# A change to a kernel

A Trainium2 kernel in raw Bass. Each change is traced through the code before it is run; then its result is given, and at the end why.

## The inputs

From the reference program:

~~~python
kernel_name = 'mk_perceiver_d2_seqx_r8_e969d4'
~~~

The reference program's inputs, by name, type and shape:

~~~text
x: float32 [16, 64, 256]
ctx_512: float32 [16, 128, 64]
L0_xattn_Wq: float32 [2048, 256]
L0_xattn_w_kc_q: float32 [16, 128, 192]
L0_xattn_w_kc_kv: float32 [16, 128, 64]
L0_xattn_W_qr: float32 [16, 192, 64]
L0_xattn_W_kr: float32 [16, 64, 64]
L0_xattn_Wo: float32 [256, 2048]
L0_attn_Wq: float32 [256, 256]
L0_attn_Wk: float32 [256, 256]
L0_attn_Wv: float32 [256, 256]
L0_attn_Wo: float32 [256, 256]
L0_ffn_SU_ug: float32 [256]
L0_ffn_SU_dp: float32 [1024]
L0_ffn_Wscale_ug: float32 [2048]
L0_ffn_Wscale_dp: float32 [256]
L0_ffn_W_up: float32 [1024, 256]
L0_ffn_W_gate: float32 [1024, 256]
L0_ffn_W_down: float32 [256, 1024]
L1_xattn_Wq: float32 [256, 256]
L1_xattn_Wkv_expand: float32 [512, 64]
L1_xattn_Wout: float32 [256, 256]
L1_attn_W_qkv: float32 [8192, 256]
L1_attn_W_z: float32 [4096, 256]
L1_attn_W_a: float32 [32, 256]
L1_attn_W_b: float32 [32, 256]
L1_attn_conv_w: float32 [8192, 4]
L1_attn_A_log: float32 [32]
L1_attn_dt_bias: float32 [32]
L1_attn_norm_w: float32 [128]
L1_attn_W_out: float32 [256, 4096]
L1_ffn_gate_w: float32 [32, 256]
L1_ffn_Wg: float32 [32, 96, 256]
L1_ffn_Wu: float32 [32, 96, 256]
L1_ffn_Wd: float32 [32, 256, 96]
~~~

## The kernel

This version passes the check below. Parts that the changes do not touch are left out, as marked.

~~~python
import numpy as np
import concourse.bass as bass
from concourse import mybir
from contextlib import ExitStack
F32 = mybir.dt.float32
ALU = mybir.AluOpType
ACT = mybir.ActivationFunctionType
AX = mybir.AxisListType
P = 128
B, S, D = 16, 64, 256
TILES = B * S // P
DC = D // P
L, DCTX = 128, 64
H0, K0, CQ, R0 = 16, 128, 192, 64
HQ = CQ // 2
NH, HD = 16, 16
PAIRS = NH // 2
INTER = 1024
IC = INTER // P
HK, HV, DK = 16, 32, 128
NE, TOPK, EI = 32, 8, 96
MC = NE * EI // P
MB = NE * EI // 512
SUB = 16
BIG = 1e30
def shape_constants():
    cols, at = [], {}
    def put(name, a):
        a = np.asarray(a, np.float32)
        full = np.zeros((P, a.shape[1]), np.float32)
        full[:a.shape[0]] = a
        at[name] = (sum(c.shape[1] for c in cols), a.shape[1])
        cols.append(full)
    def rope(length, dim):
        inv = (np.float32(1.0) / np.float32(10000.0) ** (np.arange(0, dim, 2, dtype=np.float32) / np.float32(dim))).astype(np.float32)
        f = np.arange(length, dtype=np.float32)[:, None] * inv[None, :]
        return np.repeat(np.sin(f), 2, axis=-1), np.repeat(np.cos(f), 2, axis=-1)
    i, j = np.arange(P)[:, None], np.arange(P)[None, :]
    t, s = np.arange(P)[:, None] % S, np.arange(S)[None, :]
    put("ident", i == j)
    put("after", (i > j) & (i // S == j // S))
    had = np.array([[(-1.0) ** bin(a & b).count("1") for b in range(P)] for a in range(P)])
    put("had", had)
    put("nhad", -had)
    put("tril", t >= s)
    put("upper", t <= s)
    put("eye16", np.tile(np.eye(SUB).reshape(1, -1), (P, 1)))
    put("neg", np.where(t >= s, 0.0, -BIG))
    put("eye", t == s)
    put("rows", np.concatenate([t // SUB == 1, t // SUB == 3, t // (2 * SUB) == 1], axis=1))
    put("head", np.arange(P)[:, None] // HD == np.arange(P // HD)[None, :])
# ... lines 52 to 59 stand in the diff
    put("sink", sk)
    put("coskT", ck.T)
    put("sinkT", sk.T)
    return np.concatenate(cols, axis=1), at
CONSTS, CONST_AT = shape_constants()
def build(nc, d, out):
    root = ExitStack()
    with root:
        def sb(ctx, name, shape):
            return ctx.enter_context(nc.sbuf_tensor(name, shape, F32))
        def semaphores(ctx, names, phase=""):
            made = {n: nc.alloc_semaphore(phase + n) for n in names.split()}
            def retire():
                nc.clear_and_free_semaphores(list(made.values()))
                nc.all_engine_barrier()
            ctx.callback(retire)
            return made
        X = sb(root, "X", [P, TILES, D])
        con = sb(root, "con", [P, CONSTS.shape[1]])
        HT = sb(root, "HT", [P, DC, B * S])
        bn = sb(root, "bn", [P, 4, 6])
        mv = sb(root, "mv", [P, 4, 2])
        ve = sb(root, "ve", [P, 4, 1])
        rstd = sb(root, "rstd", [P, 4, 1])
        hn = sb(root, "hn", [P, 4, D])
        carrier = sb(root, "carrier", [P, 1])
        PS = root.enter_context(nc.psum_tensor("PS", [P, 8, 512], F32))
        def C(name, rows=P):
            o, n = CONST_AT[name]
            return con[0:rows, o:o + n]
        def over(ap, n):
            return ap.unsqueeze(1).broadcast_to([ap.shape[0], n, ap.shape[1]])
        def each(ap, n):
            return ap.unsqueeze(2).broadcast_to([ap.shape[0], ap.shape[1], n])
        def norm_stats(v, i, p, stats, n):
            v.bn_stats(bn[:, p, :], X[:, bass.ds(i * 2 + p, 1), :]).then_inc(stats, 1)
            v.wait_ge(stats, n * 4 + 1)
            v.memset(carrier[:, :], 0.0)
            v.bn_aggr(mv[:, p, :], bn[:, p, :]).then_inc(stats, 1)
            v.wait_ge(stats, n * 4 + 2)
            v.tensor_scalar(ve[:, p, :], mv[:, p, 1:2], 1e-5, None, ALU.add).then_inc(stats, 1)
        def norm_root(g, n, p, stats, rooted):
            g.wait_ge(stats, n * 4 + 3)
            g.tensor_tensor(rstd[:, p, :], ve[:, p, :], C("mhalf")[:, 0:1], ALU.pow).then_inc(rooted, 1)
        def norm_apply(v, i, p, stats, rooted, turned, n):
            v.wait_ge(turned, n + 1)
            v.wait_ge(rooted, n + 1)
            v.tensor_scalar(hn[:, p, :], X[:, bass.ds(i * 2 + p, 1), :], mv[:, p, 0:1], rstd[:, p, :],
                            ALU.subtract, ALU.mult).then_inc(stats, 1)
        def norm_turn(pe, n, p, bank, stats, turned):
            pe.wait_ge(stats, n * 4 + 4)
            for c in range(DC):
                mm = pe.transpose(PS[:, bank, c * P:(c + 1) * P], hn[:, p, c * P:(c + 1) * P], C("ident"))
            mm.then_inc(turned, 1)
        def hT_psum(bank):
            return PS[:, bank, 0:D].rearrange("p (c n) -> p c n", c=DC)
        mid = root.enter_context(ExitStack())
        kvr = sb(mid, "kvr", [P, B, DCTX])
        kvT = sb(mid, "kvT", [DCTX, B, L])
# ... lines 119 to 325 stand in the diff
        phase4(nc, d, sb, semaphores, C, over, each, X, PS, carrier, norm_stats, norm_root, norm_apply, norm_turn, hT_psum)
        with ExitStack() as ctx:
            s = semaphores(ctx, "stored")
            with nc.Block() as block:
                @block.sync
# ... lines 331 to 336 stand in the diff
                "out res stats root turned hT fh fhs ug th fy")
    with ExitStack() as ctx:
        aw, xw, xkv, ug, dn, wsd, su, sud = weights
        b1 = sb(ctx, "b1", [P, SLOTS, 2048])
        b2 = sb(ctx, "b2", [P, SLOTS, 2048])
        hT = sb(ctx, "hT", [P, SLOTS, DC, P])
        qT = sb(ctx, "qT", [P, SLOTS, DC, P])
        oT = sb(ctx, "oT", [P, SLOTS, DC, P])
        vb = sb(ctx, "vb", [P, SLOTS, 2 * PAIRS, 2, HD])
        mx = sb(ctx, "mx", [P, SLOTS, 16])
        rs = sb(ctx, "rs", [P, SLOTS, 16])
        s = semaphores(ctx, "f_prep f_scale f_pe f_act vzero "
                       + " ".join(f"{n}{p}" for n in PER_SLOT.split() for p in range(SLOTS)), "p2_")
        def at(t):
            return t % SLOTS, t // SLOTS
        def queries(p, b):
            return b1[0:DCTX, p, b * 1024:(b + 1) * 1024].rearrange("p (g n) -> p g n", n=P)
# ... lines 354 to 357 left out
        def ctxT(p):
            return b2[:, p, 0:1024].rearrange("p (g n) -> p g n", n=P)
        def keys(p, c, b):
            o = (c * 2 + b) * 512
            return b1[:, p, o:o + 512]
# ... lines 363 to 373 left out
        with nc.Block() as block:
            @block.sync
            def _(sp):
                def load(t):
                    p, n = at(t)
                    if n:
                        sp.wait_ge(s[f"sc{p}"], n * 4)
                    sp.dma_start(b1[0:DCTX, p, :], TTd[:, 2 * t:2 * t + 2, :, :].rearrange("p b h s -> p (b h s)")).then_inc(s[f"tt{p}"], 16)
                load(0); load(1); load(2); load(3); load(4); load(5); load(6); load(7)
            @block.tensor
            def _(pe):
# ... lines 385 to 388 left out
                def score_x(t, b):
                    p, n = at(t)
                    if b == 0:
                        pe.wait_ge(s[f"tt{p}"], n * 16 + 16)
                        if n:
                            pe.wait_ge(s[f"hT{p}"], n * 4)
# ... lines 395 to 412 left out
                def context(t):
                    p, n = at(t)
                    pe.wait_ge(s[f"pt{p}"], n * 4 + 2)
                    for b in range(2):
# ... lines 417 to 419 left out
                        mm.then_inc(s[f"cx{p}"], 1)
# ... lines 421 to 426 left out
                def turn(t, q):
                    p, n = at(t)
                    pe.wait_ge(s[f"stats{p}"], (n * 4 + q) * 4 + 4)
                    for c in range(DC):
                        mm = pe.transpose(PS[:, 2 * p + TURN_BANK[q], c * P:(c + 1) * P], hn[:, p, c * P:(c + 1) * P], C("ident"))
                    mm.then_inc(s[f"turned{p}"], 1)
                def project(t, a):
                    p, n = at(t)
                    wq = aw[:, :, 0:D] if a == 0 else xw[:, :, 0:D]
                    pe.wait_ge(s[f"hT{p}"], n * 4 + 2 * a + 1)
# ... lines 437 to 487 left out
                def hadamard(t):
                    p, n = at(t)
                    pe.wait_ge(s[f"hT{p}"], n * 4 + 2)
# ... lines 491 to 495 left out
                def up_gate(t, b):
# ... lines 497 to 507 left out
                    mm.then_inc(s[f"ug{p}"], 1)
# ... lines 509 to 544 left out
            def _(a):
                def keep_fold():
                    a.wait_ge(s["f_pe"], 1)
                    a.activation(b2[:, 2, :], PS[:, 4:8, :].rearrange("p k n -> p (k n)"), ACT.Copy).then_inc(s["f_act"], 1)
# ... lines 549 to 562 left out
                def keep_hT(t, q):
# ... lines 564 to 628 left out
            def _(g):
# ... lines 630 to 644 left out
                def root(t, q):
                    p, n = at(t)
                    g.wait_ge(s[f"stats{p}"], (n * 4 + q) * 4 + 3)
                    g.tensor_tensor(rstd[:, p, :], ve[:, p, :], C("mhalf")[:, 0:1], ALU.pow).then_inc(s[f"root{p}"], 1)
# ... lines 649 to 658 left out
            def _(v):
# ... lines 660 to 770 left out
def phase3(nc, d, sb, semaphores, C, over, each, X, HT, PS, carrier):
    TK = B * S
    with ExitStack() as ctx:
        ga = sb(ctx, "ga", [P, TILES, 2 * HV])
        with ExitStack() as c2:
# ... lines 776 to 783 left out
            with nc.Block() as block:
                @block.sync
                def _(sp):
                    sp.dma_start(wab[:, :, :], d["gdn_ab"]).then_inc(s["ab_in"], 16)
                    sp.dma_start(al[:, :], d["gdn_al"].partition_broadcast(P)).then_inc(s["ab_in"], 16)
                    sp.dma_start(dtb[:, :], d["gdn_dt"].partition_broadcast(P)).then_inc(s["ab_in"], 16)
                @block.tensor
                def _(pe):
                    pe.wait_ge(s["ab_in"], 48)
                    for n in range(TILES):
                        for k in range(DC):
                            mm = pe.matmul(PS[:, 0, n * 2 * HV:(n + 1) * 2 * HV], HT[:, k, n * P:(n + 1) * P], wab[:, k, :],
                                           start=(k == 0), stop=(k == DC - 1))
                    mm.then_inc(s["ab_mm"], 1)
                @block.vector
                def _(v):
# ... lines 800 to 815 left out
                def _(a):
                    a.wait_ge(s["ab_v"], 2)
                    a.activation(eb, bv, ACT.Exp).then_inc(s["ab_a"], 1)
                    a.activation(al[:, :], al[:, :], ACT.Exp).then_inc(s["ab_a"], 1)
                    a.activation(ea, av, ACT.Abs).then_inc(s["ab_a"], 1)
                    a.wait_ge(s["ab_a"], 3)
                    a.activation(ea, ea, ACT.Exp, scale=-1.0).then_inc(s["ab_a"], 1)
                    a.wait_ge(s["ab_a"], 4)
                    a.activation(ea, ea, ACT.Ln, bias=1.0).then_inc(s["ab_a"], 1)
        KW = DC * 2 * DK
# ... lines 826 to 829 left out
        wk = sb(ctx, "wkq", [P, KW])
# ... lines 831 to 858 left out
        T = sb(ctx, "T", [P, 2, TILES, S])
        TT16 = sb(ctx, "TT16", [P, 2, TILES, S])
        TT = sb(ctx, "TT", [P, 2, TILES, S])
# ... lines 862 to 865 left out
        ms = sb(ctx, "ms", [P, 2, TILES])
# ... lines 867 to 893 left out
        with nc.Block() as block:
            @block.sync
            def _(sp):
# ... lines 897 to 973 left out
            def _(pe):
# ... lines 975 to 1085 left out
                def grow(j, k):
# ... lines 1087 to 1092 left out
                    for m in range(2 * TILES):
                        for b in range(2):
                            r = slice(64 * b, 64 * b + S)
                            turned = TT16 if k == 4 else TT
# ... lines 1097 to 1194 left out
            def _(a):
# ... lines 1196 to 1308 left out
            def _(g):
# ... lines 1310 to 1326 left out
                    g.tensor_tensor(rr[:, par, :], nm[:, :], C("mhalf")[:, 0:2 * TILES], ALU.pow).then_inc(s["rr"], 1)
# ... lines 1328 to 1387 left out
            def _(v):
# ... lines 1389 to 1445 left out
                def sum_o(hv):
                    v.tensor_reduce(ms[:, hv, :], so[:, hv, :].rearrange("p (n c) -> p n c", c=DK), AX.X, ALU.add).then_inc(s["ms"], 1)
# ... lines 1448 to 1450 left out
                def gates(j):
# ... lines 1452 to 1461 left out
                    v.wait_ge(s["ms"], j * 4 + 2)
                    v.tensor_tensor(ms[:, :, :], ms[:, :, :], over(r2[:, j % 2, TILES:2 * TILES], 2), ALU.mult).then_inc(s["ms"], 1)
                    v.wait_ge(s["ms"], j * 4 + 3)
                    v.tensor_scalar(ms[:, :, :], ms[:, :, :], 1.0 / (4 * DK * DK), 1e-6, ALU.mult, ALU.add).then_inc(s["ms"], 1)
# ... lines 1466 to 1517 left out
def phase4(nc, d, sb, semaphores, C, over, each, X, PS, carrier, norm_stats, norm_root, norm_apply, norm_turn, hT_psum):
    W = NE * EI
    with ExitStack() as ctx:
        wr = sb(ctx, "w_router", [P, DC, NE])
# ... lines 1522 to 1524 left out
        hT = sb(ctx, "hT4", [P, 2, DC, P])
# ... lines 1526 to 1534 left out
        s = semaphores(ctx, "wsm wdn " + "".join(f"wup{m} " for m in range(MB)) + " ".join(f"{n}{p}" for n in names.split() for p in range(2)), "p4_")
        with nc.Block() as block:
            @block.sync
            def _(sp):
                sp.dma_start(wr[:, :, :], d["moe_gate"]).then_inc(s["wsm"], 16)
                for m in range(MB):
                    b = slice(m * 512, (m + 1) * 512)
                    sp.dma_start(wg[:, :, b], d["moe_g"][:, :, b]).then_inc(s[f"wup{m}"], 16)
                    sp.dma_start(wu[:, :, b], d["moe_u"][:, :, b]).then_inc(s[f"wup{m}"], 16)
                sp.dma_start(wd[:, :, :], d["moe_d"]).then_inc(s["wdn"], 16)
            @block.tensor
            def _(pe):
                for p in range(2):
                    pe.sem_inc(s[f"turned{p}"], 1)
                pe.wait_ge(s["wsm"], 16)
                with pe.Fori(0, TILES // 2) as i:
# ... lines 1551 to 1553 left out
                    for p in range(2):
                        pe.wait_ge(s[f"hT{p}"], i + 1)
# ... lines 1556 to 1569 left out
                    for p in range(2):
# ... lines 1571 to 1584 left out
                        mm.then_inc(s[f"dn{p}"], 1)
            @block.scalar
            def _(a):
                for p in range(2):
                    a.sem_inc(s[f"aT{p}"], 2)
                with a.Fori(0, TILES // 2) as i:
                    for p in range(2):
                        a.wait_ge(s[f"turned{p}"], i + 2)
                        a.activation(hT[:, p, :, :], hT_psum(4 * p), ACT.Copy).then_inc(s[f"hT{p}"], 1)
# ... lines 1594 to 1600 left out
                    for p in range(2):
                        for m in range(MB):
                            a.wait_ge(s[f"ht{p}"], i * MB + m + 1)
                            a.activation(acT[:, p, m * 512:(m + 1) * 512], PS[:, 4 * p + m % 2, :], ACT.Copy).then_inc(s[f"aT{p}"], 1)
            @block.gpsimd
            def _(g):
                with g.Fori(0, TILES // 2) as i:
                    for p in range(2):
                        norm_root(g, i, p, s[f"stats{p}"], s[f"root{p}"])
            @block.vector
            def _(v):
                for p in range(2):
                    v.sem_inc(s[f"res{p}"], 1)
                    v.sem_inc(s[f"y{p}"], 4)
                with v.Fori(0, TILES // 2) as i:
# ... lines 1616 to 1619 left out
                    for p in range(2):
                        rt = s[f"rt{p}"]
                        v.wait_ge(s[f"lgt{p}"], i + 1)
                        v.tensor_reduce(lm[:, p, :], PS[:, 4 * p + 3, 0:NE], AX.X, ALU.max).then_inc(rt, 1)
                        v.wait_ge(rt, i * 6 + 1)
                        v.tensor_scalar(lg[:, p, :], PS[:, 4 * p + 3, 0:NE], lm[:, p, :], None, ALU.subtract).then_inc(rt, 1)
                    for p in range(2):
# ... lines 1627 to 1633 left out
                        v.tensor_reduce(lm[:, p, :], top[:, p, :], AX.X, ALU.add).then_inc(rt, 1)
# ... lines 1635 to 1640 left out
                    for p in range(2):
                        yy = s[f"y{p}"]
                        y0 = i * (2 * MB + 1) + 4
                        for m in range(MB):
                            out = act[:, p, m * 512:(m + 1) * 512]
                            v.wait_ge(s[f"th{p}"], i * MB + m + 1)
                            v.scalar_tensor_tensor(out, th[:, p, m % 2, :], 1.0, PS[:, 4 * p + 2 * (m % 2), :], ALU.add, ALU.mult).then_inc(yy, 1)
                            v.wait_ge(yy, y0 + 2 * m + 1)
                            v.tensor_tensor(out, out, PS[:, 4 * p + 2 * (m % 2) + 1, :], ALU.mult).then_inc(yy, 1)
                        v.wait_ge(yy, y0 + 2 * MB)
                        x = act[:, p, :].rearrange("p (e i) -> p e i", i=EI)
                        v.tensor_tensor(x, x, each(rw[:, p, :], EI), ALU.mult).then_inc(yy, 1)
                    for p in range(2):
                        v.wait_ge(s[f"dn{p}"], i + 1)
                        t = bass.ds(i * 2 + p, 1)
                        v.tensor_tensor(X[:, t, :], X[:, t, :], PS[:, 4 * p + 2, 0:D].unsqueeze(1), ALU.add).then_inc(s[f"res{p}"], 1)
def layouts(i):
    def T(a):
        return np.ascontiguousarray(a)
    g = {k: np.asarray(v) for k, v in i.items()}
    n = {"consts": CONSTS, "x": g["x"]}
    ctx = g["ctx_512"]
# ... lines 1663 to 1671 stand in the diff
    n["xattn_w"] = np.concatenate([chunks(T(g["L1_xattn_Wq"].T)), chunks(T(g["L1_xattn_Wout"].T))], axis=2)
    n["xattn_kv"] = T(g["L1_xattn_Wkv_expand"].T)
    n["ffn_ug"] = chunks(T(np.concatenate([g["L0_ffn_W_up"], g["L0_ffn_W_gate"]], axis=0).T))
    n["ffn_ws"] = g["L0_ffn_Wscale_ug"].reshape(1, -1)
    n["ffn_dn"] = chunks(T(g["L0_ffn_W_down"].T))
    n["ffn_wsd"] = g["L0_ffn_Wscale_dp"].reshape(1, -1)
    n["ffn_su"] = T(g["L0_ffn_SU_ug"].reshape(DC, P).T)
    n["ffn_sud"] = T(g["L0_ffn_SU_dp"].reshape(IC, P).T)
    wqkv = chunks(T(g["L1_attn_W_qkv"].T))
    wz = chunks(T(g["L1_attn_W_z"].T))
    cw = g["L1_attn_conv_w"].reshape(-1, P, 4)
    wo = chunks(T(g["L1_attn_W_out"].T))
    packs = []
# ... lines 1685 to 1712 left out
~~~

## The check

Each version is built for the chip and then run in the instruction-level simulator with its race detector on. The run must end, and the outputs must be finite and agree with the reference within bounds. A version can fail by a data race, a semaphore race, a deadlock, NaN or inf, wrong values, a read of memory that it has not written, or a refusal by the build. The simulator fills memory that was never written with NaN and refuses most reads of bytes that still belong to an earlier tile.

## Change 1, to the kernel above

~~~diff
--- before.py
+++ after.py
@@ -52,8 +52,10 @@
     put("mhalf", np.full((P, 32), -0.5))
     put("ones", np.ones((P, 1)))
     sq, cq = rope(S, CQ)
-    put("cosq", np.concatenate([cq[:, :HQ].T, cq[:, HQ:].T], axis=1))
-    put("sinq", np.concatenate([sq[:, :HQ].T, sq[:, HQ:].T], axis=1))
+    c0, c1, s0, s1 = cq[:, :HQ].T, cq[:, HQ:].T, sq[:, :HQ].T, sq[:, HQ:].T
+    k = HQ - 64
+    put("cosq", np.concatenate([np.concatenate([x, x[:k]]) for x in (c0, c1)] + [np.concatenate([c0[k:], c1[k:]])], axis=1))
+    put("sinq", np.concatenate([np.concatenate([x, x[:k]]) for x in (s0, s1)] + [np.concatenate([-s0[k:], s1[k:]])], axis=1))
     sk, ck = rope(L, DCTX)
     sk = sk * np.where(np.arange(DCTX) < DCTX // 2, -1.0, 1.0)
     put("cosk", ck)
@@ -119,207 +121,11 @@
         ctT = sb(mid, "ctT", [DCTX, TILES, 2, S])
         TTd = nc.dram_tensor("queries_scratch", (DCTX, B, H0, S), F32, kind="Internal").ap()
         W2 = sb(mid, "W2", [P, H0 // 2, D])
-        with ExitStack() as ctx:
-            cxT = sb(ctx, "cxT", [DCTX, B, L])
-            cxr = sb(ctx, "cxr", [DCTX, B, L])
-            cx = sb(ctx, "cx", [P, B, DCTX])
-            cr = sb(ctx, "cr", [P, B, DCTX])
-            s = semaphores(ctx, "p0_in p0_ct p0_x p0_kv p0_dve p0_stats0 p0_stats1 p0_root0 p0_root1 p0_turned0 p0_turned1 p0_hT0 p0_hT1")
-            with nc.Block() as block:
-                @block.sync
-                def _(sp):
-                    sp.dma_start(con[:, :], d["consts"]).then_inc(s["p0_x"], 16)
-                    sp.dma_start(X[:, :, :], d["x"].rearrange("(n b) s c -> (b s) n c", b=2)).then_inc(s["p0_x"], 16)
-                    sp.dma_start(cxT[:, :, :], d["ctxT"]).then_inc(s["p0_in"], 16)
-                    sp.dma_start(cxr[:, :, :], d["ctxT_rolled"]).then_inc(s["p0_in"], 16)
-                    sp.dma_start(cx[:, :, :], d["ctx"]).then_inc(s["p0_in"], 16)
-                    sp.dma_start(cr[:, :, :], d["ctx_rolled"]).then_inc(s["p0_in"], 16)
-                    sp.dma_start(ctT[:, :, :, :].rearrange("p t b s -> p (t b) s"), d["ctxT"][:, :, 0:S]).then_inc(s["p0_ct"], 16)
-                    sp.wait_ge(s["p0_ct"], 16)
-                @block.vector
-                def _(v):
-                    v.wait_ge(s["p0_x"], 32)
-                    with v.Fori(0, TILES // 2) as i:
-                        for p in range(2):
-                            norm_stats(v, i, p, s[f"p0_stats{p}"], i)
-                        for p in range(2):
-                            norm_apply(v, i, p, s[f"p0_stats{p}"], s[f"p0_root{p}"], s[f"p0_turned{p}"], i)
-                    v.wait_ge(s["p0_in"], 64)
-                    v.tensor_tensor(kvT[:, :, :], cxT[:, :, :], over(C("coskT", DCTX), B), ALU.mult).then_inc(s["p0_dve"], 1)
-                    v.tensor_tensor(cxr[:, :, :], cxr[:, :, :], over(C("sinkT", DCTX), B), ALU.mult).then_inc(s["p0_dve"], 1)
-                    v.tensor_tensor(kvr[:, :, :], cx[:, :, :], over(C("cosk"), B), ALU.mult).then_inc(s["p0_dve"], 1)
-                    v.tensor_tensor(cr[:, :, :], cr[:, :, :], over(C("sink"), B), ALU.mult).then_inc(s["p0_dve"], 1)
-                    v.wait_ge(s["p0_dve"], 2)
-                    v.tensor_tensor(kvT[:, :, :], kvT[:, :, :], cxr[:, :, :], ALU.add).then_inc(s["p0_kv"], 1)
-                    v.wait_ge(s["p0_dve"], 4)
-                    v.tensor_tensor(kvr[:, :, :], kvr[:, :, :], cr[:, :, :], ALU.add).then_inc(s["p0_kv"], 1)
-                @block.gpsimd
-                def _(g):
-                    g.wait_ge(s["p0_x"], 32)
-                    with g.Fori(0, TILES // 2) as i:
-                        for p in range(2):
-                            norm_root(g, i, p, s[f"p0_stats{p}"], s[f"p0_root{p}"])
-                @block.tensor
-                def _(pe):
-                    for p in range(2):
-                        pe.sem_inc(s[f"p0_turned{p}"], 1)
-                    with pe.Fori(0, TILES // 2) as i:
-                        for p in range(2):
-                            pe.wait_ge(s[f"p0_hT{p}"], i + 1)
-                            norm_turn(pe, i, p, p, s[f"p0_stats{p}"], s[f"p0_turned{p}"])
-                @block.scalar
-                def _(a):
-                    for p in range(2):
-                        a.sem_inc(s[f"p0_hT{p}"], 1)
-                    with a.Fori(0, TILES // 2) as i:
-                        for p in range(2):
-                            a.wait_ge(s[f"p0_turned{p}"], i + 2)
-                            a.activation(HT[:, :, bass.ds(i * 2 * P + p * P, P)], hT_psum(p), ACT.Copy).then_inc(s[f"p0_hT{p}"], 1)
         weights = (aw, xw, xkv, ug, dn, wsd, su, sud) = tuple(
             sb(mid, name, shape) for name, shape in
             (("aw", [P, DC, 4 * D]), ("xw", [P, DC, 2 * D]), ("xkv", [DCTX, 2 * D]), ("ug", [P, DC, 2 * INTER]), ("dn", [P, IC, D]),
              ("wsd", [P, D]), ("su", [P, DC]), ("sud", [P, IC])))
-        KW = D + CQ + DCTX + D
-        RW = CQ + DCTX
-        with ExitStack() as ctx:
-            wk = sb(ctx, "wk", [P, 2, KW])
-            wsu = sb(ctx, "wsu", [P, 2 * INTER])
-            tts = sb(ctx, "tts", [DCTX, 2, 512])
-            wr = sb(ctx, "wr", [R0, 2, RW])
-            cw = sb(ctx, "cw", [P, 2, DC, CQ])
-            mw = sb(ctx, "mw", [HQ, 2, 2, DCTX])
-            ra = sb(ctx, "ra", [HQ, 2, 512])
-            rb = sb(ctx, "rb", [HQ, 2, 512])
-            rc = sb(ctx, "rc", [HQ, 2, 512])
-            rd = sb(ctx, "rd", [HQ, 2, 512])
-            r0 = sb(ctx, "r0", [HQ, 2, 512])
-            r1 = sb(ctx, "r1", [HQ, 2, 512])
-            s = semaphores(ctx, "p1_w0 p1_w1 p1_c p1_mw p1_w2 p1_cs p1_ms p1_w2s p1_q0 p1_q1 p1_prod0 p1_prod1 p1_rope0 p1_rope1 p1_t0 p1_t1 p1_ts0 p1_ts1 p1_st0 p1_st1 p1_next p1_ug")
-            with nc.Block() as block:
-                @block.sync
-                def _(sp):
-                    def load(h, p):
-                        sp.dma_start(wk[:, p, :], d["l0x_k"][bass.ds(h, 1), :, :].rearrange("a p n -> (a p) n")).then_inc(s[f"p1_w{p}"], 16)
-                        sp.dma_start(wr[:, p, :], d["l0x_r"][bass.ds(h, 1), :, :].rearrange("a p n -> (a p) n")).then_inc(s[f"p1_w{p}"], 16)
-                    for p in range(2):
-                        load(p, p)
-                        sp.sem_inc(s[f"p1_st{p}"], 16)
-                    sp.dma_start(dn[:, :, :], d["ffn_dn"]).then_inc(s["p1_next"], 16)
-                    sp.dma_start(wsu[:, :], d["ffn_ws"].partition_broadcast(P)).then_inc(s["p1_ug"], 16)
-                    sp.dma_start(ug[:, :, :], d["ffn_ug"]).then_inc(s["p1_ug"], 16)
-                    sp.dma_start(wsd[:, :], d["ffn_wsd"].partition_broadcast(P)).then_inc(s["p1_next"], 16)
-                    sp.dma_start(su[:, :], d["ffn_su"]).then_inc(s["p1_next"], 16)
-                    sp.dma_start(sud[:, :], d["ffn_sud"]).then_inc(s["p1_next"], 16)
-                    sp.dma_start(aw[:, :, :], d["attn_w"]).then_inc(s["p1_next"], 16)
-                    sp.dma_start(xw[:, :, :], d["xattn_w"]).then_inc(s["p1_next"], 16)
-                    sp.dma_start(xkv[:, :], d["xattn_kv"]).then_inc(s["p1_next"], 16)
-                    def store(h):
-                        for f in range(2):
-                            sp.wait_ge(s[f"p1_ts{f}"], h + 2)
-                            sp.dma_start(TTd[:, f * 8:(f + 1) * 8, bass.ds(h, 1), :].rearrange("p b a s -> p b (a s)"), tts[:, f, :].rearrange("p (b s) -> p b s", s=S)).then_inc(s[f"p1_st{f}"], 16)
-                    with sp.Fori(0, H0 // 2 - 1) as i:
-                        for p in range(2):
-                            sp.wait_ge(s["p1_w2"], i * 2 + p + 1)
-                            load(i * 2 + p + 2, p)
-                            store(i * 2 + p)
-                    for h in (H0 - 2, H0 - 1):
-                        store(h)
-                    for f in range(2):
-                        sp.wait_ge(s[f"p1_st{f}"], H0 * 16 + 16)
-                    sp.wait_ge(s["p1_next"], 7 * 16)
-                @block.tensor
-                def _(pe):
-                    for f in range(2):
-                        pe.sem_inc(s[f"p1_t{f}"], 1)
-                    def fold(i, p):
-                        pe.wait_ge(s[f"p1_w{p}"], i * 32 + 32)
-                        pe.wait_ge(s["p1_w2s"], i * 2 + p + 1)
-                        for c in range(DC):
-                            mm = pe.matmul(PS[:, 0, c * CQ:(c + 1) * CQ], wk[:, p, c * P:(c + 1) * P],
-                                           wk[:, p, D:D + CQ], start=True, stop=True)
-                        mm.then_inc(s["p1_c"], 1)
-                        for c in range(2):
-                            mm = pe.matmul(PS[0:HQ, 1, c * DCTX:(c + 1) * DCTX], wr[:, p, c * HQ:(c + 1) * HQ],
-                                           wr[:, p, CQ:RW], start=True, stop=True)
-                        mm.then_inc(s["p1_mw"], 1)
-                        pe.matmul(PS[64 * p:64 * p + DCTX, 1, P:P + D], wk[:, p, D + CQ:D + CQ + DCTX],
-                                  wk[:, p, D + CQ + DCTX:KW], start=True, stop=True).then_inc(s["p1_w2"], 1)
-                    def queries(i, p, last):
-                        h = i * 2 + p
-                        pe.wait_ge(s["p1_cs"], h + 1)
-                        for f in range(2):
-                            for c in range(2):
-                                for k in range(DC):
-                                    mm = pe.matmul(PS[0:HQ, 2 + 2 * f + c, :], cw[:, p, k, c * HQ:(c + 1) * HQ],
-                                                   HT[:, k, f * 512:(f + 1) * 512], start=(k == 0), stop=(k == DC - 1))
-                            mm.then_inc(s[f"p1_q{f}"], 1)
-                        pe.wait_ge(s["p1_ms"], h + 1)
-                        for f in range(2):
-                            pe.wait_ge(s[f"p1_rope{f}"], h * 2 + 2)
-                            pe.wait_ge(s[f"p1_ts{f}"], h + 1)
-                            pe.matmul(PS[0:DCTX, 6 + f, :], mw[:, p, 0, :], r0[:, f, :], start=True, stop=False)
-                            pe.matmul(PS[0:DCTX, 6 + f, :], mw[:, p, 1, :], r1[:, f, :], start=False, stop=True).then_inc(s[f"p1_t{f}"], 1)
-                            if f == 0 and not last:
-                                fold(i + p, 1 - p)
-                    fold(0, 0)
-                    with pe.Fori(0, H0 // 2 - 1) as i:
-                        for p in range(2):
-                            queries(i, p, False)
-                    for p in range(2):
-                        queries(H0 // 2 - 1, p, p == 1)
-                @block.scalar
-                def _(a):
-                    a.sem_inc(s["p1_w2s"], 1)
-                    for f in range(2):
-                        a.sem_inc(s[f"p1_ts{f}"], 1)
-                    def folded(i, p):
-                        h = i * 2 + p
-                        a.wait_ge(s["p1_c"], h + 1)
-                        a.activation(cw[:, p, :, :], PS[:, 0, 0:DC * CQ].rearrange("p (c n) -> p c n", c=DC), ACT.Copy).then_inc(s["p1_cs"], 1)
-                        a.wait_ge(s["p1_w2"], h + 1)
-                        a.activation(mw[:, p, :, :], PS[0:HQ, 1, 0:2 * DCTX].rearrange("p (c n) -> p c n", c=2), ACT.Copy).then_inc(s["p1_ms"], 1)
-                        a.activation(W2[64 * p:64 * p + DCTX, bass.ds(i, 1), :], PS[64 * p:64 * p + DCTX, 1, P:P + D].unsqueeze(1), ACT.Copy).then_inc(s["p1_w2s"], 1)
-                    def queries(i, p, last):
-                        h = i * 2 + p
-                        for f in range(2):
-                            a.wait_ge(s[f"p1_t{f}"], h + 2)
-                            a.wait_ge(s[f"p1_st{f}"], h * 16 + 16)
-                            a.activation(tts[:, f, :], PS[0:DCTX, 6 + f, :], ACT.Copy).then_inc(s[f"p1_ts{f}"], 1)
-                            if f == 0 and not last:
-                                folded(i + p, 1 - p)
-                    folded(0, 0)
-                    with a.Fori(0, H0 // 2 - 1) as i:
-                        for p in range(2):
-                            queries(i, p, False)
-                    for p in range(2):
-                        queries(H0 // 2 - 1, p, p == 1)
-                @block.gpsimd
-                def _(g):
-                    g.wait_ge(s["p1_ug"], 32)
-                    for k in range(DC):
-                        g.tensor_tensor(ug[:, k, :], ug[:, k, :], wsu[:, :], ALU.mult)
-                @block.vector
-                def _(v):
-                    def table(name, c):
-                        return over(C(name, HQ)[:, c * S:(c + 1) * S], 512 // S)
-                    def view(ap):
-                        return ap.rearrange("p (b s) -> p b s", s=S)
-                    with v.Fori(0, H0 // 2) as i:
-                        for p in range(2):
-                            h = i * 2 + p
-                            for f in range(2):
-                                prod, rope = s[f"p1_prod{f}"], s[f"p1_rope{f}"]
-                                q0, q1 = view(PS[0:HQ, 2 + 2 * f, :]), view(PS[0:HQ, 3 + 2 * f, :])
-                                v.wait_ge(s[f"p1_q{f}"], h + 1)
-                                v.wait_ge(s[f"p1_t{f}"], h + 1)
-                                v.tensor_tensor(view(ra[:, f, :]), q0, table("cosq", 0), ALU.mult).then_inc(prod, 1)
-                                v.tensor_tensor(view(rb[:, f, :]), q1, table("sinq", 0), ALU.mult).then_inc(prod, 1)
-                                v.tensor_tensor(view(rc[:, f, :]), q1, table("cosq", 1), ALU.mult).then_inc(prod, 1)
-                                v.tensor_tensor(view(rd[:, f, :]), q0, table("sinq", 1), ALU.mult).then_inc(prod, 1)
-                                v.wait_ge(prod, h * 4 + 2)
-                                v.tensor_tensor(r0[:, f, :], ra[:, f, :], rb[:, f, :], ALU.subtract).then_inc(rope, 1)
-                                v.wait_ge(prod, h * 4 + 4)
-                                v.tensor_tensor(r1[:, f, :], rc[:, f, :], rd[:, f, :], ALU.add).then_inc(rope, 1)
+        phase1(nc, d, sb, semaphores, C, over, X, HT, PS, con, carrier, bn, mv, ve, rstd, hn, kvr, kvT, ctT, TTd, W2, weights)
         phase2(nc, d, sb, semaphores, C, over, each, X, HT, PS, carrier, bn, mv, ve, rstd, hn, kvr, kvT, ctT, TTd, W2, weights)
         mid.close()
         phase3(nc, d, sb, semaphores, C, over, each, X, HT, PS, carrier)
@@ -331,6 +137,296 @@
                 def _(sp):
                     sp.dma_start(out.rearrange("(n b) s c -> (b s) n c", b=2), X[:, :, :]).then_inc(s["stored"], 16)
                     sp.wait_ge(s["stored"], 16)
+def phase1(nc, d, sb, semaphores, C, over, X, HT, PS, con, carrier, bn, mv, ve, rstd, hn, kvr, kvT, ctT, TTd, W2, weights):
+    KW = D + CQ + DCTX + D
+    RW = CQ + DCTX
+    QT = HQ - 64
+    TILE_BANK = (2, 3, 2, 3, 5, 6, 5, 6)
+    with ExitStack() as ctx:
+        aw, xw, xkv, ug, dn, wsd, su, sud = weights
+        cxT = sb(ctx, "cxT", [DCTX, B, L])
+        cxr = sb(ctx, "cxr", [DCTX, B, L])
+        cx = sb(ctx, "cx", [P, B, DCTX])
+        cr = sb(ctx, "cr", [P, B, DCTX])
+        wk = sb(ctx, "wk", [P, 2, KW])
+        wr = sb(ctx, "wr", [R0, 2, RW])
+        wsu = sb(ctx, "wsu", [P, 2 * INTER])
+        cw = sb(ctx, "cw", [P, 2, DC, 3 * P])
+        mw = sb(ctx, "mw", [P, 2, 3, P])
+        ra = sb(ctx, "ra", [P, 2, 512])
+        rb = sb(ctx, "rb", [P, 2, 512])
+        rc = sb(ctx, "rc", [P, 2, 512])
+        rd = sb(ctx, "rd", [P, 2, 512])
+        re = sb(ctx, "re", [P, 2, 512])
+        rf = sb(ctx, "rf", [P, 2, 512])
+        sw = sb(ctx, "sw", [P, 2, 512])
+        rot = sb(ctx, "rot", [P, 2, 3, 512])
+        tts = sb(ctx, "tts", [P, 2, 512])
+        s = semaphores(ctx, "xa xb cons ctx ctt w0 w1 ug next zero kv kvd stats root turned hT cf mf wf cs ms ws "
+                            "q0 q1 sw0 sw1 prod0 prod1 last0 last1 rope0 rope1 t0 t1 ts0 ts1 st0 st1", "p1_")
+        PAIRS0 = H0 // 2
+        def qbank(f, t):
+            return 2 + 3 * f + t
+        def view(ap):
+            return ap.rearrange("p (b s) -> p b s", s=S)
+        with nc.Block() as block:
+            @block.sync
+            def _(sp):
+                def load(h):
+                    if h > 1:
+                        sp.wait_ge(s["wf"], h - 1)
+                    sp.dma_start(wk[:, h % 2, :], d["l0x_k"][h:h + 1, :, :].rearrange("a p n -> (a p) n")).then_inc(s[f"w{h % 2}"], 16)
+                    sp.dma_start(wr[:, h % 2, :], d["l0x_r"][h:h + 1, :, :].rearrange("a p n -> (a p) n")).then_inc(s[f"w{h % 2}"], 16)
+                def store(u, f):
+                    sp.wait_ge(s[f"ts{f}"], u + 1)
+                    for i in range(2):
+                        h = 2 * u + i
+                        sp.dma_start(TTd[:, f * 8:(f + 1) * 8, h:h + 1, :].rearrange("p b a s -> p b (a s)"),
+                                     view(tts[64 * i:64 * i + DCTX, f, :])).then_inc(s[f"st{f}"], 16)
+                def ahead(u):
+                    if u == 0:
+                        sp.dma_start(dn[:, :, :], d["ffn_dn"]).then_inc(s["next"], 16)
+                        sp.dma_start(wsd[:, :], d["ffn_wsd"].partition_broadcast(P)).then_inc(s["next"], 16)
+                    if u == 1:
+                        sp.dma_start(wsu[:, :], d["ffn_ws"].partition_broadcast(P)).then_inc(s["ug"], 16)
+                        sp.dma_start(su[:, :], d["ffn_su"]).then_inc(s["next"], 16)
+                        sp.dma_start(sud[:, :], d["ffn_sud"]).then_inc(s["next"], 16)
+                    if u == 2:
+                        sp.dma_start(ug[:, :, :], d["ffn_ug"]).then_inc(s["ug"], 16)
+                    if u == 3:
+                        sp.dma_start(aw[:, :, :], d["attn_w"]).then_inc(s["next"], 16)
+                    if u == 4:
+                        sp.dma_start(xw[:, :, :], d["xattn_w"]).then_inc(s["next"], 16)
+                        sp.dma_start(xkv[:, :], d["xattn_kv"]).then_inc(s["next"], 16)
+                half = TILES // 2
+                x = d["x"].rearrange("(n b) s c -> (b s) n c", b=2)
+                sp.dma_start(X[:, 0:half, :], x[:, 0:half, :]).then_inc(s["xa"], 16)
+                sp.dma_start(con[:, :], d["consts"]).then_inc(s["cons"], 16)
+                sp.dma_start(X[:, half:TILES, :], x[:, half:TILES, :]).then_inc(s["xb"], 16)
+                load(0)
+                load(1)
+                sp.dma_start(cxT[:, :, :], d["ctxT"]).then_inc(s["ctx"], 16)
+                sp.dma_start(cxr[:, :, :], d["ctxT_rolled"]).then_inc(s["ctx"], 16)
+                sp.dma_start(cx[:, :, :], d["ctx"]).then_inc(s["ctx"], 16)
+                sp.dma_start(cr[:, :, :], d["ctx_rolled"]).then_inc(s["ctx"], 16)
+                sp.dma_start(ctT[:, :, :, :].rearrange("p t b s -> p (t b) s"), d["ctxT"][:, :, 0:S]).then_inc(s["ctt"], 16)
+                load(2)
+                load(3)
+                for u in range(PAIRS0):
+                    ahead(u)
+                    if u + 2 < PAIRS0:
+                        load(2 * u + 4)
+                    store(u, 0)
+                    if u + 2 < PAIRS0:
+                        load(2 * u + 5)
+                    store(u, 1)
+                for f in range(2):
+                    sp.wait_ge(s[f"st{f}"], PAIRS0 * 32)
+                sp.wait_ge(s["ctt"], 16)
+                sp.wait_ge(s["next"], 7 * 16)
+            @block.tensor
+            def _(pe):
+                def turn(t):
+                    pe.wait_ge(s["stats"], t * 4 + 4)
+                    if t >= 2 and t % 4 >= 2:
+                        pe.wait_ge(s["hT"], t - 1)
+                    for c in range(DC):
+                        mm = pe.transpose(PS[:, TILE_BANK[t], c * P:(c + 1) * P], hn[:, t % 4, c * P:(c + 1) * P], C("ident"))
+                    mm.then_inc(s["turned"], 1)
+                def fold(h):
+                    p = h % 2
+                    pe.wait_ge(s[f"w{p}"], (h // 2) * 32 + 32)
+                    if h > 0:
+                        pe.wait_ge(s["ws"], h)
+                    for c in range(DC):
+                        mm = pe.matmul(PS[:, 0, c * CQ:(c + 1) * CQ], wk[:, p, c * P:(c + 1) * P],
+                                       wk[:, p, D:D + CQ], start=True, stop=True)
+                    mm.then_inc(s["cf"], 1)
+                    kr = wr[:, p, CQ:RW]
+                    if p == 0:
+                        for t in range(2):
+                            mm = pe.matmul(PS[0:HQ, 1, t * DCTX:(t + 1) * DCTX], wr[:, p, t * HQ:(t + 1) * HQ], kr, start=True, stop=True)
+                    else:
+                        for t in range(2):
+                            pe.matmul(PS[HQ:P, 1, t * DCTX:(t + 1) * DCTX], wr[:, p, t * QT:(t + 1) * QT], kr, start=True, stop=True,
+                                      tile_position=(0, HQ))
+                        mm = pe.matmul(PS[:, 1, 2 * DCTX:3 * DCTX], wr[:, p, 2 * QT:CQ], kr, start=True, stop=True)
+                    mm.then_inc(s["mf"], 1)
+                    pe.matmul(PS[64 * p:64 * p + DCTX, 1, D:2 * D], wk[:, p, D + CQ:D + CQ + DCTX],
+                              wk[:, p, D + CQ + DCTX:KW], start=True, stop=True).then_inc(s["wf"], 1)
+                def queries(u, f):
+                    if f == 0:
+                        pe.wait_ge(s["cs"], u * 3 + 3)
+                    if u == 0:
+                        pe.wait_ge(s["hT"], 4 * f + 4)
+                    else:
+                        pe.wait_ge(s[f"ts{f}"], u)
+                    for t in range(3):
+                        for k in range(DC):
+                            mm = pe.matmul(PS[:, qbank(f, t), :], cw[:, u % 2, k, t * P:(t + 1) * P],
+                                           HT[:, k, f * 512:(f + 1) * 512], start=(k == 0), stop=(k == DC - 1))
+                    mm.then_inc(s[f"q{f}"], 1)
+                def keys(u, f):
+                    if f == 0:
+                        pe.wait_ge(s["ms"], u * 3 + 3)
+                    pe.wait_ge(s[f"rope{f}"], u * 3 + 3)
+                    for t in range(3):
+                        mm = pe.matmul(PS[:, qbank(f, 0), :], mw[:, u % 2, t, :], rot[:, f, t, :], start=(t == 0), stop=(t == 2))
+                    mm.then_inc(s[f"t{f}"], 1)
+                pe.wait_ge(s["cons"], 16)
+                for t in range(4):
+                    turn(t)
+                fold(0)
+                fold(1)
+                pe.wait_ge(s["zero"], 1)
+                for u in range(PAIRS0):
+                    queries(u, 0)
+                    if u == 0:
+                        for t in range(4, 8):
+                            turn(t)
+                    queries(u, 1)
+                    if u + 1 < PAIRS0:
+                        fold(2 * u + 2)
+                    keys(u, 0)
+                    if u + 1 < PAIRS0:
+                        fold(2 * u + 3)
+                    keys(u, 1)
+            @block.scalar
+            def _(a):
+                def keep_hT(t):
+                    a.wait_ge(s["turned"], t + 1)
+                    a.activation(HT[:, :, t * P:(t + 1) * P], PS[:, TILE_BANK[t], 0:D].rearrange("p (c n) -> p c n", c=DC),
+                                 ACT.Copy).then_inc(s["hT"], 1)
+                def folded(h):
+                    u, p = h // 2, h % 2
+                    x = PS[:, 0, 0:DC * CQ].rearrange("p (k n) -> p k n", k=DC)
+                    y = PS[:, 1, 0:2 * DCTX].rearrange("p (t n) -> p t n", t=2)
+                    a.wait_ge(s["cf"], h + 1)
+                    if p == 0:
+                        for t in range(2):
+                            z = a.activation(cw[:, u % 2, :, t * P:t * P + HQ], x[:, :, t * HQ:(t + 1) * HQ], ACT.Copy)
+                        z.then_inc(s["cs"], 1)
+                    else:
+                        for t in range(2):
+                            z = a.activation(cw[:, u % 2, :, t * P + HQ:(t + 1) * P], x[:, :, t * QT:(t + 1) * QT], ACT.Copy)
+                        z.then_inc(s["cs"], 1)
+                        a.activation(cw[:, u % 2, :, 2 * P:3 * P], x[:, :, 2 * QT:CQ], ACT.Copy).then_inc(s["cs"], 1)
+                    a.wait_ge(s["mf"], h + 1)
+                    if h < 4:
+                        a.wait_ge(s["zero"], 1)
+                    if p == 0:
+                        a.activation(mw[0:HQ, u % 2, 0:2, 0:DCTX], y[0:HQ, :, :], ACT.Copy).then_inc(s["ms"], 1)
+                    else:
+                        a.activation(mw[HQ:P, u % 2, 0:2, DCTX:P], y[HQ:P, :, :], ACT.Copy).then_inc(s["ms"], 1)
+                        a.activation(mw[:, u % 2, 2, DCTX:P], PS[:, 1, 2 * DCTX:3 * DCTX], ACT.Copy).then_inc(s["ms"], 1)
+                    a.wait_ge(s["wf"], h + 1)
+                    a.activation(W2[64 * p:64 * p + DCTX, u, :], PS[64 * p:64 * p + DCTX, 1, D:2 * D], ACT.Copy).then_inc(s["ws"], 1)
+                def swap(u, f):
+                    a.wait_ge(s[f"q{f}"], u + 1)
+                    if u > 0:
+                        a.wait_ge(s[f"rope{f}"], u * 3)
+                    x = PS[:, qbank(f, 2), :]
+                    a.activation(sw[0:64, f, :], x[64:P, :], ACT.Copy)
+                    a.activation(sw[64:P, f, :], x[0:64, :], ACT.Copy).then_inc(s[f"sw{f}"], 1)
+                def keep_keys(u, f):
+                    a.wait_ge(s[f"t{f}"], u + 1)
+                    if u > 0:
+                        a.wait_ge(s[f"st{f}"], u * 32)
+                    a.activation(tts[:, f, :], PS[:, qbank(f, 0), :], ACT.Copy).then_inc(s[f"ts{f}"], 1)
+                for t in range(4):
+                    keep_hT(t)
+                folded(0)
+                folded(1)
+                for u in range(PAIRS0):
+                    if u == 0:
+                        for t in range(4, 8):
+                            keep_hT(t)
+                    swap(u, 0)
+                    swap(u, 1)
+                    if u + 1 < PAIRS0:
+                        folded(2 * u + 2)
+                    keep_keys(u, 0)
+                    if u + 1 < PAIRS0:
+                        folded(2 * u + 3)
+                    keep_keys(u, 1)
+            @block.gpsimd
+            def _(g):
+                g.memset(mw[:, :, :, :], 0.0).then_inc(s["zero"], 1)
+                g.wait_ge(s["cons"], 16)
+                for t in range(TILES):
+                    g.wait_ge(s["stats"], t * 4 + 3)
+                    g.tensor_tensor(rstd[:, t % 4, :], ve[:, t % 4, :], C("mhalf")[:, 0:1], ALU.pow).then_inc(s["root"], 1)
+                g.wait_ge(s["ug"], 32)
+                for k in range(DC):
+                    g.tensor_tensor(ug[:, k, :], ug[:, k, :], wsu[:, :], ALU.mult)
+            @block.vector
+            def _(v):
+                def norm_stats(t):
+                    p = t % 4
+                    v.bn_stats(bn[:, p, :], X[:, t, :]).then_inc(s["stats"], 1)
+                    v.wait_ge(s["stats"], t * 4 + 1)
+                    v.memset(carrier[:, :], 0.0)
+                    v.bn_aggr(mv[:, p, :], bn[:, p, :]).then_inc(s["stats"], 1)
+                    v.wait_ge(s["stats"], t * 4 + 2)
+                    v.tensor_scalar(ve[:, p, :], mv[:, p, 1:2], 1e-5, None, ALU.add).then_inc(s["stats"], 1)
+                def norm_apply(t):
+                    p = t % 4
+                    if t >= 4:
+                        v.wait_ge(s["turned"], t - 3)
+                    v.wait_ge(s["root"], t + 1)
+                    v.tensor_scalar(hn[:, p, :], X[:, t, :], mv[:, p, 0:1], rstd[:, p, :],
+                                    ALU.subtract, ALU.mult).then_inc(s["stats"], 1)
+                def table(name, t):
+                    return over(C(name)[:, t * S:(t + 1) * S], 512 // S)
+                def rope(u, f):
+                    a, b, c = (view(PS[:, qbank(f, t), :]) for t in range(3))
+                    prod, done = s[f"prod{f}"], s[f"rope{f}"]
+                    v.wait_ge(s[f"q{f}"], u + 1)
+                    if u > 0:
+                        v.wait_ge(s[f"t{f}"], u)
+                    v.tensor_tensor(view(ra[:, f, :]), a, table("cosq", 0), ALU.mult).then_inc(prod, 1)
+                    v.tensor_tensor(view(rb[:, f, :]), b, table("sinq", 0), ALU.mult).then_inc(prod, 1)
+                    v.tensor_tensor(view(rc[:, f, :]), b, table("cosq", 1), ALU.mult).then_inc(prod, 1)
+                    v.tensor_tensor(view(rd[:, f, :]), a, table("sinq", 1), ALU.mult).then_inc(prod, 1)
+                    v.wait_ge(prod, u * 4 + 2)
+                    v.tensor_tensor(rot[:, f, 0, :], ra[:, f, :], rb[:, f, :], ALU.subtract).then_inc(done, 1)
+                    v.wait_ge(prod, u * 4 + 4)
+                    v.tensor_tensor(rot[:, f, 1, :], rc[:, f, :], rd[:, f, :], ALU.add).then_inc(done, 1)
+                    v.wait_ge(s[f"sw{f}"], u + 1)
+                    v.tensor_tensor(view(re[:, f, :]), c, table("cosq", 2), ALU.mult).then_inc(s[f"last{f}"], 1)
+                    v.tensor_tensor(view(rf[:, f, :]), view(sw[:, f, :]), table("sinq", 2), ALU.mult).then_inc(s[f"last{f}"], 1)
+                    v.wait_ge(s[f"last{f}"], u * 2 + 2)
+                    v.tensor_tensor(rot[:, f, 2, :], re[:, f, :], rf[:, f, :], ALU.add).then_inc(done, 1)
+                def latent(k):
+                    if k == 0:
+                        v.wait_ge(s["ctx"], 64)
+                        v.tensor_tensor(kvT[:, :, :], cxT[:, :, :], over(C("coskT", DCTX), B), ALU.mult).then_inc(s["kvd"], 1)
+                    if k == 1:
+                        v.tensor_tensor(cxr[:, :, :], cxr[:, :, :], over(C("sinkT", DCTX), B), ALU.mult).then_inc(s["kvd"], 1)
+                    if k == 2:
+                        v.wait_ge(s["kvd"], 2)
+                        v.tensor_tensor(kvT[:, :, :], kvT[:, :, :], cxr[:, :, :], ALU.add).then_inc(s["kv"], 1)
+                    if k == 3:
+                        v.tensor_tensor(kvr[:, :, :], cx[:, :, :], over(C("cosk"), B), ALU.mult).then_inc(s["kvd"], 1)
+                    if k == 4:
+                        v.tensor_tensor(cr[:, :, :], cr[:, :, :], over(C("sink"), B), ALU.mult).then_inc(s["kvd"], 1)
+                    if k == 5:
+                        v.wait_ge(s["kvd"], 4)
+                        v.tensor_tensor(kvr[:, :, :], kvr[:, :, :], cr[:, :, :], ALU.add).then_inc(s["kv"], 1)
+                v.wait_ge(s["xa"], 16)
+                for t in range(TILES):
+                    if t == TILES // 2:
+                        v.wait_ge(s["xb"], 16)
+                    norm_stats(t)
+                    if t > 0:
+                        norm_apply(t - 1)
+                norm_apply(TILES - 1)
+                v.wait_ge(s["cons"], 16)
+                for u in range(PAIRS0):
+                    rope(u, 0)
+                    rope(u, 1)
+                    if 1 <= u <= 6:
+                        latent(u - 1)
 def phase2(nc, d, sb, semaphores, C, over, each, X, HT, PS, carrier, bn, mv, ve, rstd, hn, kvr, kvT, ctT, TTd, W2, weights):
     SLOTS = 4
     PER_SLOT = ("tt sc sm ex nr nn tp pt cx ct qk vm q vv kb av ot "
@@ -1663,9 +1759,13 @@
     rolled = np.concatenate([ctx[..., DCTX // 2:], ctx[..., :DCTX // 2]], axis=-1)
     n["ctx"], n["ctx_rolled"] = T(ctx.transpose(1, 0, 2)), T(rolled.transpose(1, 0, 2))
     n["ctxT"], n["ctxT_rolled"] = T(ctx.transpose(2, 0, 1)), T(rolled.transpose(2, 0, 1))
-    n["l0x_k"] = np.concatenate([g["L0_xattn_Wq"].reshape(H0, K0, D), g["L0_xattn_w_kc_q"], g["L0_xattn_w_kc_kv"],
+    k = HQ - 64
+    order = np.concatenate([np.arange(k), HQ + np.arange(k), np.arange(k, HQ), np.arange(HQ + k, CQ)])
+    kcq, qr = g["L0_xattn_w_kc_q"].copy(), g["L0_xattn_W_qr"].copy()
+    kcq[1::2], qr[1::2] = kcq[1::2][:, :, order], qr[1::2][:, order, :]
+    n["l0x_k"] = np.concatenate([g["L0_xattn_Wq"].reshape(H0, K0, D), kcq, g["L0_xattn_w_kc_kv"],
                                  g["L0_xattn_Wo"].T.reshape(H0, K0, D)], axis=2)
-    n["l0x_r"] = np.concatenate([g["L0_xattn_W_qr"].transpose(0, 2, 1), g["L0_xattn_W_kr"].transpose(0, 2, 1)], axis=2)
+    n["l0x_r"] = np.concatenate([qr.transpose(0, 2, 1), g["L0_xattn_W_kr"].transpose(0, 2, 1)], axis=2)
     def chunks(a):
         return T(a.reshape(-1, P, a.shape[1]).transpose(1, 0, 2))
     n["attn_w"] = np.concatenate([chunks(g["L0_attn_" + w]) for w in ("Wq", "Wk", "Wv", "Wo")], axis=2)
~~~

### Trace

1. The hunks, in diff order.
 - Constants: `cosq` and `sinq` become three 64-column tables on 128 rows.
 - `build`: the old phase 0 and phase 1 blocks go, with all `p0_` and old `p1_` semaphores, and a call to `phase1(...)` replaces them.
 - `phase1`, buffers: `cw`, `mw`, `ra`..`rf`, `sw`, `rot`, `tts`; banks 0, 1, `qbank` 2..7 and `TILE_BANK` 2, 3, 5, 6.
 - `phase1`, engines: sync (`load`, `store`, `ahead`), tensor (`turn`, `fold`, `queries`, `keys`), scalar (`keep_hT`, `folded`, `swap`, `keep_keys`), gpsimd (`mw` memset, roots, `ug` scaling), vector (norm, `rope`, `latent`).
 - `layouts`: odd heads get permuted columns through `order`.

2. Tables. HQ = 96 and k = 32. `np.concatenate([x, x[:k]])` gives 96 + 32 = 128 rows, and `c0[k:]` with `c1[k:]` gives 64 + 64 = 128. The width is 192, so `table(name, t)` for t = 0, 1, 2 stays inside. The last sine table is `-s0[k:]` over `s1[k:]`, which fits c·cos + swapped·sin. Shapes and signs agree.

3. Permutation. `order` lists 0..31, 96..127, 32..95, 128..191. For an odd head `folded` copies x columns 0..31 and 32..63 into rows 96..127 of query tiles 0 and 1, and 64..191 into tile 2. These match the table rows, and the same `order` is applied to `kcq` and `qr`. The mapping holds.

4. Space, per partition. The phase buffers are cxT 8K, cxr 8K, cx 4K, cr 4K, wk 6K, wr 2K, wsu 8K, cw 6K, mw 3K, six products 24K, sw 4K, rot 12K and tts 4K, about 93K. The weights add about 39K. X, HT, hn, kvr, kvT, ctT and W2 add about 44K, and `con` several more. The sum is well short of the roughly 208 KiB that the Trainium skill gives as usable SBUF.

5. PSUM and operands. In `fold`, the odd head writes `PS[HQ:P, 1, ...]` with M = 32 and `tile_position=(0, HQ)`. The output start 96 is one of the column starts that the skill's TensorE page lists (0/32/64/96). Bank 1 columns run 0..191 for the key folds and 256..511 for W2. Query outputs are 512 fp32, one bank each. The scalar copies `sw[0:64] <- x[64:P]` start on quadrant boundaries. No illegal operand shows here.

6. Vector norm, run by hand. The semaphore `stats` is now one counter for all tiles. Its increments are three in `norm_stats` (`bn_stats`, `bn_aggr`, `tensor_scalar`) and one in `norm_apply`, all on vector. The thresholds assume four per tile: `v.wait_ge(s["stats"], t * 4 + 1)`, then `t * 4 + 2`.
 The loop is `norm_stats(t)` followed by `if t > 0: norm_apply(t - 1)`.
 - t = 0: `bn_stats` makes 1, the wait for 1 passes, `bn_aggr` makes 2, the wait for 2 passes, `tensor_scalar` makes 3. No apply follows.
 - t = 1: `bn_stats` makes 4. Then `v.wait_ge(s["stats"], 5)`.
 The fourth increment of tile 0 belongs to `norm_apply(0)`, which stands after this wait on the same queue.

7. Can another engine supply the fifth increment? Tensor and gpsimd only wait on `stats`: `pe.wait_ge(s["stats"], t * 4 + 4)` and `g.wait_ge(s["stats"], t * 4 + 3)`. Scalar and sync never name it. There is no initial `sem_inc` on it in `phase1`, and `s = semaphores(ctx, ...)` allocates under the prefix `p1_`, so no other phase feeds it. The value stays at 4 and vector never leaves the wait for 5.

8. Did the removed code have the same order problem? It kept one `p0_stats{p}` per slot p, and each semaphore saw stats then apply in turn, four increments for each i. Merging into one counter while delaying the apply by a tile is what breaks the count.

9. Others while vector stands still. Gpsimd's root(0) waits for 3, passes, and writes `rstd[:, 0, :]`; its root(1) waits for 7 and stops. On tensor, `turn(0)` waits for `cons` at 16 and `stats` at 4. The second is met by `bn_stats` of tile 1, not by the apply. Tensor therefore transposes `hn[:, 0, :]`, which nothing has written, into bank 2, and scalar's `keep_hT(0)` copies it to HT. `turn(1)` waits for 8 and stops. So NaN data also moves on the way; whether that is reported before the stall depends on how strictly intermediate values are examined.

10. Tail of the stall. `fold(0)` follows `turn(3)` on tensor, so `wf` never rises, and sync stops at `load(2)`, which waits for `wf` at 1. Scalar waits for `turned` at 2. Every engine ends blocked, and no DMA in flight raises `stats`.

11. Remaining places, were the norm to finish. `queries(u, f)` waits for `ts{f}` at u, so the bank holding the previous keys has been drained. `rope(u)` waits for `t{f}` at u before rewriting `rot`, and `swap(u)` waits for `rope{f}` at 3u before rewriting `sw`. `keys` waits for `rope{f}` at 3u + 3, after the last reads of the query banks. For u = 7 that is 24, equal to 8 trips of three. The `mw` halves left unwritten are zeroed by the gpsimd memset, and tensor waits for `zero` before any use. Stores sum to 32 per pair and 256 per f, which is `PAIRS0 * 32`. These counts close.

12. Weighing. The vector wait for 5 with only 4 increments available before it holds on every schedule, so the run cannot end. The early `turn(0)` reads unwritten `hn` and is a second consequence of the same miscount; it could surface as NaN or an unwritten read if those are trapped at the instruction. The forecast is a hang in `phase1` at tile 1's `norm_stats`.

Verdict before the run: it deadlocks (chance of passing: 2 in 100).

### Result

The version produced NaN or inf.

~~~text
NonfiniteError: PS has 32768 nan elements, 100%
~~~

## Trying a fix

Steps 6 and 9 found it: the 32768 NaN elements of `PS`, 128 rows by 256 columns, match what `keep_hT(0)` reads. Thresholds on `stats` must follow the delayed apply: tile 1 starts at 3, apply 0 makes 7. One counter also keeps `rstd` reuse ordered.

~~~diff
--- before.py
+++ after.py
@@ -228,5 +228,5 @@
             def _(pe):
                 def turn(t):
-                    pe.wait_ge(s["stats"], t * 4 + 4)
+                    pe.wait_ge(s["stats"], min(t * 4 + 7, TILES * 4))
                     if t >= 2 and t % 4 >= 2:
                         pe.wait_ge(s["hT"], t - 1)
@@ -355,5 +355,5 @@
                 g.wait_ge(s["cons"], 16)
                 for t in range(TILES):
-                    g.wait_ge(s["stats"], t * 4 + 3)
+                    g.wait_ge(s["stats"], max(t * 4 + 2, 3))
                     g.tensor_tensor(rstd[:, t % 4, :], ve[:, t % 4, :], C("mhalf")[:, 0:1], ALU.pow).then_inc(s["root"], 1)
                 g.wait_ge(s["ug"], 32)
@@ -365,8 +365,8 @@
                     p = t % 4
                     v.bn_stats(bn[:, p, :], X[:, t, :]).then_inc(s["stats"], 1)
-                    v.wait_ge(s["stats"], t * 4 + 1)
+                    v.wait_ge(s["stats"], max(t * 4, 1))
                     v.memset(carrier[:, :], 0.0)
                     v.bn_aggr(mv[:, p, :], bn[:, p, :]).then_inc(s["stats"], 1)
-                    v.wait_ge(s["stats"], t * 4 + 2)
+                    v.wait_ge(s["stats"], max(t * 4 + 1, 2))
                     v.tensor_scalar(ve[:, p, :], mv[:, p, 1:2], 1e-5, None, ALU.add).then_inc(s["stats"], 1)
                 def norm_apply(t):
~~~

Tile t above 0 now makes 4t, 4t + 1 and 4t + 2; its apply makes 4t + 7, and the last makes 32. Each wait meets its own producer, so `turn(0)` reads a written `hn` and vector passes tile 1. `turn(3)` now needs tile 4's statistics, which depend only on `xb`, so no cycle arises. The risk is a later fault that the early NaN hid, in the 96-row placement or the race rules. Chance of passing: 85 in 100.

The patched version failed with a data race.

~~~text
PsumBankConflict: PSUM bank conflict (core 0): Activation READ(PS) and the earlier PE WRITE(PS) both use PSUM bank 1, partitions 0-31, and nothing orders them: the earlier instruction is PE instruction #13 and engine Activation is only synchronized with PE instructions through #12. Two engines may not access one 2048-byte PSUM bank within the same 32-partition quadrant at the same time, reads included and whether or not their bytes overlap (here partitions 0-63 on PE and 0-95 on Activation): the bank is one single-ported RAM per partition and the hardware does not arbitrate. On trn2 the NEFF runs to completion and NRT reports TRAINIUM_NC_ERROR_TYPE_PSUM_COLLISION (NRT_EXEC_COMPLETED_WITH_ERR, code 1004), a colliding read can return corrupted data and a colliding Activation or DVE write is mostly dropped; measured for every pairing of a PE write, an Activation read or write and a DVE read or write in one block, clean across quadrants and across banks. Order the two with a semaphore wait, or put them on different banks. (neuron-cc's scheduler fences such pairs, in a pass concourse does
~~~

### A second try, on top of the first

The run got past the NaN of the first try: that cause was right and that fault is gone; one that it hid now shows. PE instruction #13 is, after eight transposes, two `cf` matmuls and two `mf` matmuls, the W2 matmul of `fold(0)`, which writes partitions 0-63 of bank 1. `mf` rises at #12, and of tensor's bank 1 signals `folded(0)` waits only for `mf` before it reads partitions 0-95 of bank 1 into `mw`; its `wf` wait stands after that read. The columns differ but the bank and quadrants do not. The removed code waited for `p1_w2` before its `mw` copy. A repair can put the `wf` wait before every read of bank 1, for even and odd heads alike; the next `fold` already waits for `ws`. The message is cut at its end.

~~~diff
--- before.py
+++ after.py
@@ -312,5 +312,5 @@
                         z.then_inc(s["cs"], 1)
                         a.activation(cw[:, u % 2, :, 2 * P:3 * P], x[:, :, 2 * QT:CQ], ACT.Copy).then_inc(s["cs"], 1)
-                    a.wait_ge(s["mf"], h + 1)
+                    a.wait_ge(s["wf"], h + 1)
                     if h < 4:
                         a.wait_ge(s["zero"], 1)
@@ -320,5 +320,4 @@
                         a.activation(mw[HQ:P, u % 2, 0:2, DCTX:P], y[HQ:P, :, :], ACT.Copy).then_inc(s["ms"], 1)
                         a.activation(mw[:, u % 2, 2, DCTX:P], PS[:, 1, 2 * DCTX:3 * DCTX], ACT.Copy).then_inc(s["ms"], 1)
-                    a.wait_ge(s["wf"], h + 1)
                     a.activation(W2[64 * p:64 * p + DCTX, u, :], PS[64 * p:64 * p + DCTX, 1, D:2 * D], ACT.Copy).then_inc(s["ws"], 1)
                 def swap(u, f):
~~~

`wf` rises with the last bank 1 write of a fold, and tensor meets no wait between `mf` and `wf`, so the moved wait orders the pair without a cycle. `mf` is still raised but no longer waited on, which is harmless. Query banks look ordered: vector waits for `sw` before its read of tile 2, and `keys` waits for `rope`. What remains is a later fault hidden until now, such as the 96-row placement. Chance of passing: 85 in 100.

The patched version passed the check.

The run confirms the second repair with the first in place; the patched version was not run on a chip. It cures both faults. What it gives up is the copy of the `mw` halves beside the W2 matmul, an overlap that was the fault; `mf` is now raised for nothing. In the first forecast, "depend only on `xb`" is false: vector reaches tile 4 after `norm_apply(2)`, which waits for `root`, and that needs `cons`.

## Why change 1 failed

The first deciding rule comes from the code: a `wait_ge` tests a value, not which instruction produced it. Before the change each slot's apply preceded that slot's next statistics.

The second is the PSUM rule of the Trainium skill: two engines must be ordered per bank and quadrant, whatever the columns. The removed `p1_w2` wait did that.

A chip would be harmed too: the transpose would take stale `hn` bytes, and the wait for 5 could not end.

The trace in hindsight. Steps 6 to 9 reached the miscount and even the early `turn(0)`. Step 12 rightly called the early read a second consequence of the miscount, but went wrong in its end: "The forecast is a hang in `phase1` at tile 1's `norm_stats`." It let the hang outrank the NaN. The check fails NaN or inf, and `turn(0)` on tensor and `keep_hT(0)` on scalar had their waits met while vector merely stood still. A stall is known only when no engine can go on, so the NaN read came earlier.

Steps 5 and 11 did not test bank 1 for order between engines. Step 5 listed its columns, 0..191 and 256..511, but disjoint columns are no protection. The first version could not show this, since `turn(1)` blocks before `fold(0)`; the run of the first try did.

To carry over. When one semaphore counts several steps per tile and a change delays one step into the next tile, list the increments in the new issue order and find which one meets each wait. If the count both releases a reader early and stalls another queue, forecast what the released reader does first. Then check each PSUM bank that holds several results: two accesses by different engines that share a quadrant need an order, whichever comes first and whatever columns they touch.
